# A change to a kernel

A Trainium2 kernel in raw Bass. Each change is traced through the code before it is run; then its result is given, and at the end why.

## The inputs

From the reference program:

~~~python
kernel_name = 'mk_decoder_postln_d4_seqx_r8_5c126a'
~~~

The reference program's inputs, by name, type and shape:

~~~text
x: float32 [8, 128, 128]
ctx_768: float32 [8, 77, 96]
mask_BxS_bf1: bool [8, 128]
mask_BxS2_bf1: bool [8, 77]
L0_attn_Wq: float32 [128, 128]
L0_attn_Wk: float32 [128, 128]
L0_attn_Wv: float32 [128, 128]
L0_xattn_Wq: float32 [128, 1024]
L0_xattn_Wk: float32 [96, 1024]
L0_xattn_Wv: float32 [96, 1024]
L0_xattn_Wo: float32 [1024, 128]
L0_xattn_bo: float32 [128]
L0_ffn_W1: float32 [128, 512]
L0_ffn_b1: float32 [512]
L0_ffn_A1: float32 [3, 128, 8]
L0_ffn_B1: float32 [3, 8, 512]
L0_ffn_R1: float32 [128, 3]
L0_ffn_W2: float32 [512, 128]
L0_ffn_b2: float32 [128]
L0_ffn_A2: float32 [3, 512, 8]
L0_ffn_B2: float32 [3, 8, 128]
L0_ffn_R2: float32 [512, 3]
L1_attn_qkv_w: float32 [384, 128]
L1_attn_qkv_b: float32 [384]
L1_attn_proj_w: float32 [128, 128]
L1_attn_proj_b: float32 [128]
L1_xattn_Wq: float32 [128, 1024]
L1_xattn_Wk: float32 [96, 1024]
L1_xattn_Wv: float32 [96, 1024]
L1_xattn_Wo: float32 [1024, 128]
L1_xattn_bo: float32 [128]
L1_ffn_clip_x: float32 [1]
L1_ffn_clip_down: float32 [1]
L1_ffn_w_gate: float32 [352, 128]
L1_ffn_w_up: float32 [352, 128]
L1_ffn_w_down: float32 [128, 352]
L2_attn_Wq: float32 [128, 128]
L2_attn_Wk: float32 [128, 128]
L2_attn_Wv: float32 [256, 128]
L2_attn_Wg: float32 [256, 128]
L2_attn_Wo: float32 [128, 256]
L2_attn_g_norm_w: float32 [64]
L2_xattn_Wq: float32 [128, 128]
L2_xattn_Wk: float32 [96, 128]
L2_xattn_Wv: float32 [96, 128]
L2_xattn_W_film_in: float32 [128, 256]
L2_xattn_b_film_in: float32 [256]
L2_xattn_W_film_out: float32 [128, 256]
L2_xattn_b_film_out: float32 [256]
L2_xattn_g_norm_in: float32 [128]
L2_xattn_b_norm_in: float32 [128]
L2_xattn_g_norm_out: float32 [128]
L2_xattn_b_norm_out: float32 [128]
L2_xattn_g_ffn: float32 [128]
L2_xattn_b_ffn: float32 [128]
L2_xattn_W1: float32 [128, 512]
L2_xattn_b1: float32 [512]
L2_xattn_W2: float32 [512, 128]
L2_xattn_b2: float32 [128]
L2_xattn_log_dt: float32 [128]
L2_xattn_A_re: float32 [128, 64]
L2_xattn_A_im: float32 [128, 64]
L2_xattn_C_re: float32 [128, 64]
L2_xattn_C_im: float32 [128, 64]
L2_xattn_D_skip: float32 [128]
L2_xattn_mod_gate: float32 []
L2_ffn_Wg: float32 [16, 128]
L2_ffn_We_gate: float32 [16, 64, 128]
L2_ffn_We_up: float32 [16, 64, 128]
L2_ffn_We_down: float32 [16, 128, 64]
L2_ffn_Ws_gate: float32 [256, 128]
L2_ffn_Ws_up: float32 [256, 128]
L2_ffn_Ws_down: float32 [128, 256]
L2_ffn_Wsg: float32 [1, 128]
L3_attn_wq: float32 [128, 128]
L3_attn_wk: float32 [128, 128]
L3_attn_wv: float32 [128, 128]
L3_attn_wo: float32 [128, 128]
L3_xattn_Wq: float32 [128, 512]
L3_xattn_Wk: float32 [96, 512]
L3_xattn_Wv: float32 [96, 512]
L3_xattn_Wo: float32 [512, 128]
L3_xattn_bo: float32 [128]
L3_ffn_W_r: float32 [128, 128]
L3_ffn_W_k: float32 [128, 128]
L3_ffn_W_v: float32 [128, 128]
L3_ffn_mu_r: float32 [128]
L3_ffn_mu_k: float32 [128]
~~~

## The kernel

This version passes the check below. Parts that the changes do not touch are left out, as marked.

~~~python
from contextlib import ExitStack
import concourse.bass as bass
from concourse import mybir
F32 = mybir.dt.float32
ALU = mybir.AluOpType
ACT = mybir.ActivationFunctionType
AX = mybir.AxisListType.X
B, S, D = 8, 128, 128
SK, DC = 77, 96
SLOTS = range(4)
HALVES = B // len(SLOTS)
GH = 8
# ... lines 13 to 33 left out
LATE = {
# ... lines 35 to 38 left out
    "l2x_maskf": (128, 616), "l2x_tmaskf": (128, 8),
    "l2f_wr": (128, 17), "l2f_gate": (128, 1280), "l2f_up": (128, 1280), "l2f_down": (128, 1280),
    "l2f_sel": (17, 1280),
    "l3a_w": (128, 512), "l3a_wv": (128, 128), "l3a_wo": (128, 128), "l3a_cos": (128, 128),
# ... lines 43 to 49 stand in the diff
COL = {n: i for i, n in enumerate([
    "l0x_bo", "l1x_bo", "l3x_bo", "l1a_bp", "clip_x", "clip_down", "g_in", "b_in", "g_ffn", "b_ffn",
    "g_out", "b_out", "b2", "gate", "mu_r", "mu_k", "log_dt", "d_skip"])}
LOAD_ORDER = [
    ["cols", "l0a_w", "ident", "center", "mean", "ones_row"],
    ["l0x_wq", "l0x_wk", "l0x_wv", "l0x_wo"],
    ["l0f_ar1", "l0f_w1", "l0f_b1", "l0f_ar2", "l0f_w2", "l0f_b2"],
# ... lines 57 to 63 stand in the diff
    ["l3x_wq", "l3x_wk", "l3x_wv", "l3x_wo"],
    ["l3f_w"],
]
LOAD_NAMES = ["l0a", "l0x", "l0f", "l1a", "l1x", "l1f", "l2a", "l2x", "l2f", "l3a", "l3x", "l3f"]
LOAD_LAST = ["l2f", "l3a", "l3x", "l3f"]
def st_norm(p):
    return f"pe:{p}cent act:{p}sq pe:{p}var act:{p}lnv act:{p}rstd dve:{p}x".split()
# ... lines 71 to 103 left out
def st_film():
    top = [f"dve:l2x.{n}{r}" for r in range(TOP_K // 8) for n in ("top", "cut")]
    return ["pe:l2x.qk", "pe:l2x.v", "act:l2x.qc", "dve:l2x.kc", "pe:l2x.scores", "dve:l2x.vc", "dve:l2x.scaled",
            "pool:l2x.work", *top, *"""dve:l2x.nmax act:l2x.exp dve:l2x.picked dve:l2x.sum
            dve:l2x.rsum dve:l2x.rmean dve:l2x.probs dve:l2x.mean pe:l2x.meanT act:l2x.meanTc pe:l2x.ct act:l2x.ctc
# ... lines 109 to 115 stand in the diff
    steps = """pe:l2f.route dve:l2f.nmax act:l2f.exp act:l2f.expw dve:l2f.w1 dve:l2f.w dve:l2f.top dve:l2f.two
        dve:l2f.cut dve:l2f.sel dve:l2f.sum dve:l2f.rsum dve:l2f.gates pe:l2f.gT act:l2f.gTc""".split()
    for g in range(5):
        steps += [f"pe:l2f.gu{g}", f"act:l2f.silu{g}", f"dve:l2f.u{g}", f"dve:l2f.hw{g}"]
# ... lines 120 to 129 left out
class Events:
# ... lines 131 to 139 left out
        self.last = {}
    def rank(self, name):
        return self.ranks[name]
    def value(self, eng, n, s):
        return (n + s // 4 * self.total[eng]) * (16 if eng == "sp" else 1)
    def after(self, name, s):
        eng, n = self.where[name]
        return self.sems[eng][s % 4], self.value(eng, n, s)
    def done(self, name, s):
        eng, n = self.where[name]
        assert self.last.get((eng, s), 0) == n - 1, f"{name} is out of order"
        self.last[eng, s] = n
        return self.sems[eng][s % 4], 16 if eng == "sp" else 1
# ... lines 153 to 168 left out
class Memory:
    def __init__(self, nc, ctx):
        def sb(name, shape):
            return ctx.enter_context(nc.sbuf_tensor(name, shape, F32))
# ... lines 173 to 180 left out
        self.toeplitz = self.early[:, :].rearrange("p (d t) -> p d t", d=D)
        self.x_all = sb("x_all", [128, B, S])
        self.ctx_all = sb("ctx_all", [DC, B, SK])
        self.carried = sb("carried", [128, B, 384])
        self.work = sb("work", [128, 4, 3176])
        self.y = HALVES * [sb(f"y{s}", [128, S]) for s in SLOTS]
        self.sq = HALVES * [sb(f"sq{s}", [128, S]) for s in SLOTS]
        self.rstd = HALVES * [sb(f"rstd{s}", [128, S]) for s in SLOTS]
        self.x = [self.x_all[:, b, :] for b in range(B)]
        self.ctx = [self.ctx_all[:, b, :] for b in range(B)]
# ... lines 191 to 203 stand in the diff
        mm, tr = nc.tensor.matmul, nc.tensor.transpose
        V = nc.vector
        G = nc.gpsimd
        ident = W["ident"]
        loaded = {n: ctx.enter_context(nc.semaphore(f"loaded_{n}")) for n in ["inputs", *LOAD_NAMES]}
        count = {n: 16 * len(g) for n, g in zip(LOAD_NAMES, LOAD_ORDER)}
        count["inputs"] = 16 * 2
# ... lines 211 to 217 stand in the diff
        nums = [q.num for v in sems.values() for q in v]
        cleared = range(min(nums), max(nums) + 1)
        assert len(cleared) == len(nums)
        def A(s):
            return M.ps[s][:, 0, :]
        def Bk(s):
            return M.ps[s][:, 1, :]
        def wk(s, a, n, rows=128):
            return M.work[0:rows, s % 4, a:a + n]
        def sm(s, a, n, rows=128):
            return M.small[s][0:rows, a:a + n]
        def bc(ap, shape):
            return ap.broadcast_to(shape)
# ... lines 231 to 240 left out
        def norm_pe(pe, E, s, p, y):
            yield E.rank(p + "cent")
            pe.wait_ge(*E.after(y, s))
            mm(A(s)[:, 0:128], W["center"], M.y[s][:, :], start=True, stop=True).then_inc(*E.done(p + "cent", s))
            yield E.rank(p + "var")
            pe.wait_ge(*E.after(p + "sq", s))
            mm(A(s)[:, 128:256], W["mean"], M.sq[s][:, :], start=True, stop=True).then_inc(*E.done(p + "var", s))
# ... lines 248 to 261 left out
        def l0a_pe(pe, E, s):
# ... lines 263 to 276 left out
            tr(Bk(s)[:, 128:256], wk(s, 384, 128), ident).then_inc(*E.done("l0a.probsT", s))
# ... lines 278 to 281 left out
        def l0a_act(act, E, s):
            yield E.rank("l0a.qkv")
            act.wait_ge(*E.after("l0a.proj", s))
            act_fn(wk(s, 0, 384), A(s)[:, 0:384], ACT.Copy).then_inc(*E.done("l0a.qkv", s))
# ... lines 286 to 291 left out
            act_fn(wk(s, 512, 128), Bk(s)[:, 128:256], ACT.Copy).then_inc(*E.done("l0a.probsTc", s))
        def l0a_dve(dve, E, s):
            yield E.rank("l0a.max")
            dve.wait_ge(*E.after("l0a.logits", s))
            V.tensor_reduce(sm(s, 0, 1), Bk(s)[:, 0:128], AX, ALU.max, negate=True).then_inc(*E.done("l0a.max", s))
# ... lines 297 to 306 left out
        def cross_pe(pe, E, s, p, heads, x):
# ... lines 308 to 356 left out
            pe.wait_ge(*E.after(f"{p}.{heads // GH - 1}.out", s))
# ... lines 358 to 362 left out
        def cross_act(act, E, s, p, heads):
            for g in range(heads // GH):
# ... lines 365 to 367 left out
                act_fn(wk(s, 0, 512), A(s), ACT.Copy).then_inc(*E.done(q + "qc", s))
                yield E.rank(q + "vc")
                act.wait_ge(*E.after(q + "v", s))
                act_fn(wk(s, 1024, 512, SK), A(s)[0:SK, :], ACT.Copy).then_inc(*E.done(q + "vc", s))
# ... lines 372 to 377 left out
                act_fn(wk(s, 0, 512, SK), A(s)[0:SK, :], ACT.Copy).then_inc(*E.done(q + "probsTa", s))
                yield E.rank(q + "out")
                act.wait_ge(*E.after(q + "av", s))
                act_fn(wk(s, 2152 + g * 512, 512), A(s), ACT.Copy).then_inc(*E.done(q + "out", s))
        def cross_dve(dve, E, s, p, heads):
            for g in range(heads // GH):
# ... lines 384 to 391 left out
                V.tensor_reduce(r3(sm(s, 0, GH), 2), scores, AX, ALU.max).then_inc(*E.done(q + "max", s))
# ... lines 393 to 399 left out
                V.tensor_reduce(sm(s, 8, GH), r3(probs, GH), AX, ALU.add).then_inc(*E.done(q + "sum", s))
# ... lines 401 to 418 left out
        def mole_pe(pe, E, s, x):
            if s == 0:
                pe.wait_ge(loaded["l0f"], count["l0f"])
            for k, chunks, at in (("1", 1, 0), ("2", 4, 128)):
# ... lines 423 to 426 left out
                for c in range(chunks):
                    src = M.x[s][:, :] if k == "1" else wk(s, 160 + c * 128, 128)
# ... lines 429 to 432 left out
                tr(Bk(s)[0:25, 256:384], wk(s, 0, 25), ident).then_inc(*E.done(q + "zT", s))
# ... lines 434 to 447 left out
        def mole_act(act, E, s):
            for k in "12":
# ... lines 450 to 457 left out
                act_fn(wk(s, 32, 128, 25), Bk(s)[0:25, 256:384], ACT.Copy).then_inc(*E.done(q + "zTc", s))
# ... lines 459 to 462 left out
        def mole_dve(dve, E, s, x):
            for k in "12":
# ... lines 465 to 469 left out
                V.tensor_reduce(sm(s, 0, 1), gz[:, 24:27], AX, ALU.max, negate=True).then_inc(*E.done(q + "max", s))
# ... lines 471 to 516 left out
        def flow_act(act, E, s):
# ... lines 518 to 532 left out
            act_fn(wk(s, 1152, 256), A(s)[:, 0:256], ACT.Copy).then_inc(*E.done("l1a.kvTc", s))
        def flow_dve(dve, E, s, x):
# ... lines 535 to 542 left out
            V.tensor_reduce(sm(s, 0, 2), r3(wk(s, 0, 256), 2), AX, ALU.add).then_inc(*E.done("l1a.sums", s))
# ... lines 544 to 559 left out
            V.tensor_reduce(sm(s, 4, 2), r3(wk(s, 640, 256), 2), AX, ALU.add).then_inc(*E.done("l1a.sums2", s))
# ... lines 561 to 577 left out
            V.tensor_reduce(sm(s, 8, 1), wk(s, 896, 128), AX, ALU.max, negate=True).then_inc(*E.done("l1a.srcmax", s))
# ... lines 579 to 586 left out
            V.tensor_scalar(sm(s, 10, 1), sm(s, 9, 1), 1.0 / S, None, ALU.mult).then_inc(*E.done("l1a.srcn", s))
# ... lines 588 to 617 left out
        def ffn_up_dve(dve, E, s):
# ... lines 619 to 631 left out
            V.tensor_tensor(M.carried[:, s, :], wk(s, 128, 384), Bk(s)[:, 0:384], ALU.mult).then_inc(*E.done("l1f.h", s))
# ... lines 633 to 658 left out
        def ret_pe(pe, E, s, x):
# ... lines 660 to 668 left out
            mm(Bk(s), M.x[s][:, :], W["l2a_vg"], start=True, stop=True).then_inc(*E.done("l2a.vg", s))
# ... lines 670 to 682 left out
            tr(A(s)[:, 128:256], wk(s, 2432, 128), ident).then_inc(*E.done("l2a.ogT", s))
# ... lines 684 to 688 left out
        def ret_act(act, E, s):
            yield E.rank("l2a.vgc")
            act.wait_ge(*E.after("l2a.vg", s))
            act_fn(wk(s, 768, 512), Bk(s), ACT.Copy).then_inc(*E.done("l2a.vgc", s))
# ... lines 693 to 706 left out
            act_fn(wk(s, 2560, 256), A(s)[:, 0:256], ACT.Copy).then_inc(*E.done("l2a.ogTc", s))
# ... lines 708 to 722 left out
        def ret_dve(dve, E, s, x):
# ... lines 724 to 728 left out
            V.tensor_tensor(wk(s, 1280, 512), A(s), W["l2a_decay"], ALU.mult).then_inc(*E.done("l2a.decayed", s))
            yield E.rank("l2a.ms")
            dve.wait_ge(*E.after("l2a.sq", s))
            V.tensor_reduce(sm(s, 0, 4), r3(wk(s, 1792, 256), 4), AX, ALU.add).then_inc(*E.done("l2a.ms", s))
# ... lines 733 to 744 left out
        def ret_pool(pool, E, s):
# ... lines 746 to 755 left out
            G.tensor_tensor(wk(s, 2048, 256), wk(s, 2048, 256), W["l2a_gn"], ALU.mult).then_inc(*E.done("l2a.gw", s))
        def film_pe(pe, E, s, x):
# ... lines 758 to 762 left out
            mm(A(s)[:, 128:128 + SK], W["l2x_wk"], M.ctx[s][:, :], start=True, stop=True).then_inc(*E.done("l2x.qk", s))
            yield E.rank("l2x.v")
            mm(Bk(s)[0:SK, 0:128], M.ctx[s][:, :], W["l2x_wv"], start=True, stop=True).then_inc(*E.done("l2x.v", s))
# ... lines 766 to 771 left out
            pe.wait_ge(*E.after("l2x.mean", s))
            tr(Bk(s)[0:SK, 128:256], wk(s, 1308, SK), ident).then_inc(*E.done("l2x.meanT", s))
# ... lines 774 to 785 left out
            yield E.rank("l2x.cent")
            mm(Bk(s)[:, 0:128], W["center"], M.x[s][:, :], start=True, stop=True).then_inc(*E.done("l2x.cent", s))
            yield E.rank("l2x.var")
            pe.wait_ge(*E.after("l2x.sq", s))
# ... lines 790 to 796 stand in the diff
            act_fn(wk(s, 0, 128), A(s)[:, 0:128], ACT.Copy).then_inc(*E.done("l2x.qc", s))
            yield E.rank("l2x.exp")
            act.wait_ge(*E.after("l2x.nmax", s))
            for h in range(4):
# ... lines 801 to 804 left out
            act_fn(wk(s, 1385, 128, SK), Bk(s)[0:SK, 128:256], ACT.Copy).then_inc(*E.done("l2x.meanTc", s))
            yield E.rank("l2x.ctc")
            act.wait_ge(*E.after("l2x.ct", s))
            act_fn(wk(s, 1513, 128), Bk(s)[:, 256:384], ACT.Copy).then_inc(*E.done("l2x.ctc", s))
# ... lines 809 to 823 left out
            act.wait_ge(*E.after("l2x.uT", s))
            act_fn(M.carried[:, s, 0:128], A(s)[:, 0:128], ACT.Copy)\
                .then_inc(*E.done("l2x.usave", s))
        def film_dve(dve, E, s):
# ... lines 828 to 839 left out
            V.scalar_tensor_tensor(r3(wk(s, 384, 4 * SK), 4), r3(A(s)[:, 0:4 * SK], 4), 32 ** -0.5,
                                   bc(mask, [128, 4, SK]), ALU.mult, ALU.add).then_inc(*E.done("l2x.scaled", s))
            for r in range(TOP_K // 8):
                yield E.rank(f"l2x.top{r}")
                dve.wait_ge(*E.after("l2x.work" if r == 0 else f"l2x.cut{r - 1}", s))
# ... lines 845 to 863 left out
            V.tensor_reduce(sm(s, 80, 4), r3(wk(s, 1000, 4 * SK), 4), AX, ALU.add).then_inc(*E.done("l2x.sum", s))
# ... lines 865 to 878 left out
            V.tensor_reduce(wk(s, 1308, SK), wk(s, 1000, 4 * SK).rearrange("p (h k) -> p k h", h=4), AX, ALU.add)\
                .then_inc(*E.done("l2x.mean", s))
# ... lines 881 to 885 left out
            V.tensor_scalar(wk(s, 2153, 128), wk(s, 2153, 128), M.col("g_in"), M.col("b_in"), ALU.mult, ALU.add)\
                .then_inc(*E.done("l2x.modm", s))
            yield E.rank("l2x.mod0")
            dve.wait_ge(*E.after("l2x.modm", s))
            dve.wait_ge(*E.after("l2x.filmc", s))
            V.scalar_tensor_tensor(wk(s, 2281, 128), wk(s, 1641, 128), 1.0, wk(s, 2153, 128), ALU.add, ALU.mult)\
# ... lines 892 to 905 stand in the diff
            for j in range(4):
                c = slice(j * 128, j * 128 + 128)
                mm(Bk(s)[:, c], W["l2x_w1"][:, c], wk(s, 640, 128), start=True, stop=False)
                last = mm(Bk(s)[:, c], W["l2x_b1"][:, c], W["ones_row"], start=False, stop=True)
            last.then_inc(*E.done("l2y.w1", s))
            yield E.rank("l2y.w2")
            pe.wait_ge(*E.after("l2y.gelu", s))
# ... lines 913 to 915 left out
            last.then_inc(*E.done("l2y.w2", s))
            yield from norm_pe(pe, E, s, "l2ym.", "l2y.t")
        def film_out_act(act, E, s):
            yield from norm_act(act, E, s, "l2yn.")
            yield E.rank("l2y.gelu")
            act.wait_ge(*E.after("l2y.w1", s))
            act_fn(wk(s, 768, 512), Bk(s), ACT.Gelu).then_inc(*E.done("l2y.gelu", s))
# ... lines 923 to 930 stand in the diff
            V.tensor_tensor(wk(s, 384, 128), wk(s, 384, 128), M.carried[:, s, 256:384], ALU.add)\
                .then_inc(*E.done("l2y.mod", s))
            yield E.rank("l2y.xt")
            dve.wait_ge(*E.after("l2y.mod", s))
            V.tensor_tensor(M.y[s][:, :], wk(s, 384, 128), M.x[s][:, :], ALU.add).then_inc(*E.done("l2y.xt", s))
            yield E.rank("l2yn.x")
            dve.wait_ge(*E.after("l2yn.rstd", s))
            V.tensor_tensor(wk(s, 512, 128), A(s)[:, 0:128], M.rstd[s][:, :], ALU.mult).then_inc(*E.done("l2yn.x", s))
            yield E.rank("l2y.h")
            dve.wait_ge(*E.after("l2yn.x", s))
            V.tensor_scalar(wk(s, 640, 128), wk(s, 512, 128), M.col("g_ffn"), M.col("b_ffn"), ALU.mult, ALU.add)\
                .then_inc(*E.done("l2y.h", s))
            yield E.rank("l2y.t")
            dve.wait_ge(*E.after("l2y.w2", s))
            V.scalar_tensor_tensor(M.y[s][:, :], A(s)[:, 0:128], M.col("b2"), M.y[s][:, :], ALU.add, ALU.add)\
                .then_inc(*E.done("l2y.t", s))
# ... lines 947 to 951 left out
            V.tensor_scalar(wk(s, 512, 128), wk(s, 512, 128), M.col("g_out"), M.col("b_out"), ALU.mult, ALU.add)\
                .then_inc(*E.done("l2y.xg", s))
            yield E.rank("l2y.y")
            dve.wait_ge(*E.after("l2y.xg", s))
            V.tensor_tensor(M.y[s][:, :], wk(s, 512, 128), M.x[s][:, :], ALU.add).then_inc(*E.done("l2y.y", s))
        def moe_pe(pe, E, s, x):
# ... lines 958 to 964 left out
            tr(Bk(s)[0:17, 0:128], sm(s, 44, 17), ident).then_inc(*E.done("l2f.gT", s))
# ... lines 966 to 981 left out
        def moe_act(act, E, s):
# ... lines 983 to 989 left out
            act_fn(wk(s, 0, 128, 17), Bk(s)[0:17, 0:128], ACT.Copy).then_inc(*E.done("l2f.gTc", s))
# ... lines 991 to 994 left out
        def moe_dve(dve, E, s, x):
# ... lines 996 to 1000 left out
            V.tensor_reduce(sm(s, 80, 1), A(s)[:, 0:16], AX, ALU.max, negate=True).then_inc(*E.done("l2f.nmax", s))
# ... lines 1002 to 1022 left out
            V.tensor_reduce(sm(s, 81, 1), sm(s, 44, 16), AX, ALU.add).then_inc(*E.done("l2f.sum", s))
# ... lines 1024 to 1041 left out
        def l3a_pe(pe, E, s, x):
# ... lines 1043 to 1057 left out
            tr(Bk(s)[:, 256:384], wk(s, 896, 128), ident).then_inc(*E.done("l3a.probsT", s))
# ... lines 1059 to 1064 left out
        def l3a_act(act, E, s):
            yield E.rank("l3a.v")
            act.wait_ge(*E.after("l3a.proj", s))
            act_fn(wk(s, 768, 128), Bk(s)[:, 0:128], ACT.Copy).then_inc(*E.done("l3a.v", s))
# ... lines 1069 to 1074 left out
            act_fn(wk(s, 1024, 128), Bk(s)[:, 256:384], ACT.Copy).then_inc(*E.done("l3a.probsTc", s))
            yield E.rank("l3a.out")
            act.wait_ge(*E.after("l3a.av", s))
            act_fn(wk(s, 1152, 128), Bk(s)[:, 384:512], ACT.Copy).then_inc(*E.done("l3a.out", s))
        def l3a_dve(dve, E, s, x):
# ... lines 1080 to 1084 left out
            V.tensor_reduce(sm(s, 0, 1), Bk(s)[:, 128:256], AX, ALU.max).then_inc(*E.done("l3a.max", s))
            yield E.rank("l3a.nmax")
            dve.wait_ge(*E.after("l3a.max", s))
            V.tensor_scalar(sm(s, 1, 1), sm(s, 0, 1), -D ** -0.5, None, ALU.mult).then_inc(*E.done("l3a.nmax", s))
# ... lines 1089 to 1145 left out
        def store_pe(pe, E, s, x):
            yield E.rank("out.T")
            pe.wait_ge(*E.after(x, s))
            tr(A(s)[:, 256:384], M.x[s][:, :], ident).then_inc(*E.done("out.T", s))
        def store_act(act, E, s):
            yield E.rank("out.c")
            act.wait_ge(*E.after("out.T", s))
            act_fn(M.sq[s][:, :], A(s)[:, 256:384], ACT.Copy).then_inc(*E.done("out.c", s))
        def store_sp(sp, E, s):
            yield E.rank("out.stored")
            sp.wait_ge(*E.after("out.c", s))
# ... lines 1157 to 1159 left out
            sp.wait_ge(*E.after("out.stored", s))
        low = sum(c for n, (_, c) in LATE.items() if n.startswith(("l2a", "l2x")))
        T = M.late[:, low:low + sum(LATE[n][1] for g in LOAD_LAST for n in LOAD_ORDER[LOAD_NAMES.index(g)])]
        zpow = T[:, 0:2048].rearrange("p (b c n) -> p b c n", b=16, c=2)
        upow = T[:, 2048:3072].rearrange("p (a c n) -> p a c n", a=8, c=2)
        prod = [T[:, 3072 + 2048 * k:5120 + 2048 * k].rearrange("p (b m) -> p b m", b=16) for k in range(2)]
        q_raw = T[:, 7168:8320]
        T = M.carried[:, :, :].rearrange("p a b -> p (a b)")
# ... lines 1168 to 1174 stand in the diff
            n, clock, pace = [0], [-5.0], [0.5]
            def link(ins):
                n[0] += 1
                ins.then_inc(prep_dve, 1)
                clock[0] += pace[0] if clock[0] >= 0 else 0.01
                stands.append(clock[0])
                yield clock[0]
                dve.wait_ge(prep_dve, n[0])
            yield clock[0]
            tt, ts = V.tensor_tensor, V.tensor_scalar
# ... lines 1185 to 1191 stand in the diff
            yield from link(ts(tmp[:, 2, :], tmp[:, 1, :], 1.0 / TWO_PI, ROUND, ALU.mult, ALU.add))
            yield from link(ts(tmp[:, 2, :], tmp[:, 2, :], ROUND, None, ALU.subtract))
            yield from link(V.scalar_tensor_tensor(tmp[:, 3, :], tmp[:, 2, :], -TWO_PI_HI, tmp[:, 1, :], ALU.mult, ALU.add))
            yield from link(V.scalar_tensor_tensor(tmp[:, 3, :], tmp[:, 2, :], TWO_PI_HI - TWO_PI, tmp[:, 3, :], ALU.mult, ALU.add))
# ... lines 1196 to 1206 left out
            def cmul(out, a, b, m):
# ... lines 1208 to 1212 left out
                yield from link(tt(parts[3], a[1], b[0], ALU.mult))
                tt(out[0], parts[0], parts[1], ALU.subtract)
                yield from link(tt(out[1], parts[2], parts[3], ALU.add))
            def one(v):
# ... lines 1217 to 1228 stand in the diff
            zm = tmp[:, 14:16, :]
            yield from link(ts(zm[:, 0, :], z[:, 0, :], 1.0, None, ALU.subtract))
            yield from link(V.tensor_copy(zm[:, 1, :], z[:, 1, :]))
            yield from cmul(one(tmp[:, 16:18, :]), one(ssm[:, 2:4, :]), one(zm), 1)
            conj = tmp[:, 18:20, :]
            V.tensor_copy(conj[:, 0, :], ssm[:, 0, :])
            ts(conj[:, 1, :], ssm[:, 1, :], -1.0, None, ALU.mult)
            yield from link(tt(tmp[:, 20:22, :], ssm[:, 0:2, :], ssm[:, 0:2, :], ALU.mult))
# ... lines 1237 to 1247 stand in the diff
            yield from link(ts(upow[:, :, 1, :], upow[:, :, 1, :], -1.0, None, ALU.mult))
            marks["upow"] = n[0]
# ... lines 1250 to 1258 stand in the diff
            c = COL["mu_r"]
            ts(M.omu[:, :], W["cols"][:, c:c + 2], -1.0, 1.0, ALU.mult, ALU.add)
            ts(W["l2x_maskf"], M.masks[:, 0:B * SK], 1.0, 1e30, ALU.subtract, ALU.mult)
            yield from link(V.tensor_copy(W["l2x_tmaskf"], M.masks[:, B * SK:]))
# ... lines 1263 to 1281 left out
        def prep_act_steps(act):
            yield -5
            act.wait_ge(loaded["l0a"], count["l0a"])
            act_fn(tmp[:, 39, 0:1], M.col("log_dt"), ACT.Exp).then_inc(prep_act, 1)
            yield -1
            act.wait_ge(prep_dve, marks["angles"])
            act_fn(tmp[:, 5, :], tmp[:, 0, :], ACT.Exp).then_inc(prep_act, 1)
            act_fn(tmp[:, 6, :], tmp[:, 3, :], ACT.Sin).then_inc(prep_act, 1)
            act_fn(tmp[:, 7, :], tmp[:, 4, :], ACT.Sin).then_inc(prep_act, 1)
        def prep_pool_steps(pool):
            for a in range(8):
                yield stands[marks["upow"] + a - 1] - 0.5 * (SUM_PACE if a else 0)
                pool.wait_ge(prep_dve, marks["upow"])
                if a >= 2:
                    pool.wait_ge(prep_dve, marks["upow"] + a - 1)
# ... lines 1297 to 1305 stand in the diff
            ["dve:xmax"])
        with nc.Block() as block:
            @block.vector
            def _(dve):
                def program(s):
                    yield from l0a_dve(dve, E, s)
                    yield from norm_dve(dve, E, s, "n0a.")
                    yield from cross_dve(dve, E, s, "l0x", 16)
                    yield from norm_dve(dve, E, s, "n0x.")
                    yield from mole_dve(dve, E, s, "n0x.x")
                    yield from norm_dve(dve, E, s, "n0f.")
                    yield from flow_dve(dve, E, s, "n0f.x")
                    yield from norm_dve(dve, E, s, "n1a.")
                    yield from cross_dve(dve, E, s, "l1x", 16)
                    yield from norm_dve(dve, E, s, "n1x.")
                    yield E.rank("xmax")
                    dve.wait_ge(*E.after("n1x.x", s))
                    V.tensor_reduce(M.maxima[:, s:s + 1], M.x[s][:, :], AX, ALU.max,
                                    apply_absolute_value=True).then_inc(*E.done("xmax", s))
                E.staggered(dve, program, prep_dve_steps(dve))
            @block.scalar
            def _(act):
                table["exp_ln"] = False
                def program(s):
                    yield from l0a_act(act, E, s)
                    yield from norm_act(act, E, s, "n0a.")
                    yield from cross_act(act, E, s, "l0x", 16)
                    yield from norm_act(act, E, s, "n0x.")
                    yield from mole_act(act, E, s)
                    yield from norm_act(act, E, s, "n0f.")
                    yield from flow_act(act, E, s)
                    yield from norm_act(act, E, s, "n1a.")
                    yield from cross_act(act, E, s, "l1x", 16)
                    yield from norm_act(act, E, s, "n1x.")
                E.staggered(act, program, prep_act_steps(act))
            @block.gpsimd
            def _(pool):
                def program(s):
                    yield from cross_pool(pool, E, s, "l0x", 16)
                    yield from cross_pool(pool, E, s, "l1x", 16)
                E.staggered(pool, program, prep_pool_steps(pool))
            @block.tensor
            def _(pe):
                def program(s):
                    yield from l0a_pe(pe, E, s)
                    yield from norm_pe(pe, E, s, "n0a.", "l0a.y")
                    yield from cross_pe(pe, E, s, "l0x", 16, "n0a.x")
                    yield from norm_pe(pe, E, s, "n0x.", "l0x.y")
                    yield from mole_pe(pe, E, s, "n0x.x")
                    yield from norm_pe(pe, E, s, "n0f.", "l0f.y")
                    yield from flow_pe(pe, E, s, "n0f.x")
                    yield from norm_pe(pe, E, s, "n1a.", "l1a.y")
                    yield from cross_pe(pe, E, s, "l1x", 16, "n1a.x")
                    yield from norm_pe(pe, E, s, "n1x.", "l1x.y")
                E.staggered(pe, program)
            @block.sync
            def _(sp):
                sp.dma_start(ssm, dram["ssm"]).then_inc(ssm_in, 16)
                sp.dma_start(M.x_all[:, :, :], dram["xT"]).then_inc(loaded["inputs"], 16)
                for n, names in zip(LOAD_NAMES, LOAD_ORDER):
                    for w in names if n not in LOAD_LAST else []:
                        sp.dma_start(W[w], dram[w]).then_inc(loaded[n], 16)
                    if n == "l0a":
                        sp.dma_start(M.ctx_all[:, :, :], dram["ctxT"]).then_inc(loaded["inputs"], 16)
                    if n == "l1x":
                        sp.dma_start(M.masks[:, :], dram["masks"]).then_inc(masks_in, 16)
        nc.all_engine_barrier(sems_to_clear=cleared)
        def quant_scale(at, clip, out_at):
            mx, cur = M.maxima, M.small[0]
            dve_step, act_step, pool_step, pe_step = chain
            with nc.Block() as block:
# ... lines 1377 to 1384 stand in the diff
                    if out_at == 16:
                        for v in range(9):
                            last = tr(M.ps[v // 3][:, 0, v % 3 * 128:v % 3 * 128 + 128],
                                      q_raw[:, v * 128:v * 128 + 128], ident)
                        last.then_inc(pe_step, 1)
                @block.scalar
                def _(act):
                    nc.scalar.activation(cur[:, 0:1], M.col(clip), ACT.Exp, scale=-1.0).then_inc(act_step, 1)
                    if out_at == 16:
                        act.wait_ge(pe_step, 1)
                        for k, name in enumerate(("l1f_gateT", "l1f_upT", "l1f_downT")):
                            nc.scalar.activation(W[name], M.ps[k][:, 0, 0:384], ACT.Copy).then_inc(act_step, 1)
                @block.gpsimd
                def _(pool):
                    pool.wait_ge(dve_step, 1)
                    G.partition_all_reduce(cur[:, 2:3], cur[:, 1:2], 128, bass.bass_isa.ReduceOp.max)\
                        .then_inc(pool_step, 1)
                @block.vector
                def _(dve):
                    V.tensor_reduce(cur[:, 1:2], mx[:, at:at + 8], AX, ALU.max).then_inc(dve_step, 1)
                    dve.wait_ge(act_step, 1)
                    V.tensor_scalar(cur[:, 3:4], cur[:, 0:1], 1.0, None, ALU.add).then_inc(dve_step, 1)
                    dve.wait_ge(dve_step, 2)
                    V.reciprocal(cur[:, 4:5], cur[:, 3:4]).then_inc(dve_step, 1)
                    dve.wait_ge(dve_step, 3)
                    dve.wait_ge(pool_step, 1)
                    V.tensor_scalar(mx[:, out_at:out_at + 1], cur[:, 2:3], cur[:, 4:5], 1.0 / QMAX, ALU.mult, ALU.mult)\
                        .then_inc(dve_step, 1)
                    dve.wait_ge(dve_step, 4)
                    V.reciprocal(mx[:, out_at + 1:out_at + 2], mx[:, out_at:out_at + 1]).then_inc(dve_step, 1)
            nc.all_engine_barrier(sems_to_clear=cleared)
        quant_scale(0, "clip_x", 16)
        E = Events(sems, SKEW["B"], st_ffn_up())
        with nc.Block() as block:
            @block.sync
            def _(sp):
                for n in LOAD_LAST:
                    for w in LOAD_ORDER[LOAD_NAMES.index(n)]:
                        sp.dma_start(W[w], dram[w]).then_inc(loaded[n], 16)
            @block.tensor
            def _(pe):
                def program(s):
                    yield from ffn_up_pe(pe, E, s)
                E.staggered(pe, program)
            @block.scalar
            def _(act):
                table["exp_ln"] = False
                def program(s):
                    yield from ffn_up_act(act, E, s)
                E.staggered(act, program)
            @block.vector
            def _(dve):
                def program(s):
                    yield from ffn_up_dve(dve, E, s)
                E.staggered(dve, program)
        nc.all_engine_barrier(sems_to_clear=cleared)
        quant_scale(8, "clip_down", 18)
        E = Events(sems, SKEW["C"], st_ffn_down(), st_norm("n1f."), st_ret(), st_norm("n2a."),
                   st_film())
        with nc.Block() as block:
            @block.tensor
            def _(pe):
                def program(s):
                    yield from ffn_down_pe(pe, E, s)
                    yield from norm_pe(pe, E, s, "n1f.", "l1f.y")
                    yield from ret_pe(pe, E, s, "n1f.x")
                    yield from norm_pe(pe, E, s, "n2a.", "l2a.y")
                    yield from film_pe(pe, E, s, "n2a.x")
                E.staggered(pe, program)
            @block.scalar
            def _(act):
                table["exp_ln"] = False
                def program(s):
                    yield from norm_act(act, E, s, "n1f.")
                    yield from ret_act(act, E, s)
                    yield from norm_act(act, E, s, "n2a.")
                    yield from film_act(act, E, s)
                E.staggered(act, program)
            @block.vector
            def _(dve):
                def program(s):
                    yield from ffn_down_dve(dve, E, s)
                    yield from norm_dve(dve, E, s, "n1f.")
                    yield from ret_dve(dve, E, s, "n1f.x")
                    yield from norm_dve(dve, E, s, "n2a.")
                    yield from film_dve(dve, E, s)
                E.staggered(dve, program)
            @block.gpsimd
            def _(pool):
                def program(s):
                    yield from ret_pool(pool, E, s)
                    yield from film_pool(pool, E, s)
# ... lines 1477 to 1497 stand in the diff
            st_norm("n3a."), st_cross("l3x", 8), st_norm("n3x."), st_mixffn(), st_norm("n3f."), st_store())
        with nc.Block() as block:
            @block.tensor
            def _(pe):
                def program(s):
                    yield from film_out_pe(pe, E, s)
                    yield from norm_pe(pe, E, s, "n2x.", "l2y.y")
                    yield from moe_pe(pe, E, s, "n2x.x")
                    yield from norm_pe(pe, E, s, "n2f.", "l2f.y")
                    yield from l3a_pe(pe, E, s, "n2f.x")
                    yield from norm_pe(pe, E, s, "n3a.", "l3a.y")
                    yield from cross_pe(pe, E, s, "l3x", 8, "n3a.x")
                    yield from norm_pe(pe, E, s, "n3x.", "l3x.y")
                    yield from mixffn_pe(pe, E, s)
                    yield from norm_pe(pe, E, s, "n3f.", "l3f.y")
                    yield from store_pe(pe, E, s, "n3f.x")
                E.staggered(pe, program)
            @block.scalar
            def _(act):
                table["exp_ln"] = False
                def program(s):
                    yield from film_out_act(act, E, s)
                    yield from norm_act(act, E, s, "n2x.")
                    yield from moe_act(act, E, s)
                    yield from norm_act(act, E, s, "n2f.")
                    yield from l3a_act(act, E, s)
                    yield from norm_act(act, E, s, "n3a.")
                    yield from cross_act(act, E, s, "l3x", 8)
                    yield from norm_act(act, E, s, "n3x.")
                    yield from mixffn_act(act, E, s)
                    yield from norm_act(act, E, s, "n3f.")
                    yield from store_act(act, E, s)
                E.staggered(act, program)
            @block.vector
            def _(dve):
                def program(s):
                    yield from film_out_dve(dve, E, s)
                    yield from norm_dve(dve, E, s, "n2x.")
                    yield from moe_dve(dve, E, s, "n2x.x")
                    yield from norm_dve(dve, E, s, "n2f.")
                    yield from l3a_dve(dve, E, s, "n2f.x")
                    yield from norm_dve(dve, E, s, "n3a.")
                    yield from cross_dve(dve, E, s, "l3x", 8)
                    yield from norm_dve(dve, E, s, "n3x.")
                    yield from mixffn_dve(dve, E, s, "n3x.x")
                    yield from norm_dve(dve, E, s, "n3f.")
                E.staggered(dve, program)
            @block.gpsimd
            def _(pool):
                def program(s):
                    yield from rotate_pool(pool, E, s, "l3a.")
                    yield from cross_pool(pool, E, s, "l3x", 8)
                E.staggered(pool, program)
            @block.sync
            def _(sp):
                def program(s):
                    yield from store_sp(sp, E, s)
                E.staggered(sp, program)
        nc.all_engine_barrier(sems_to_clear=cleared)
# ... lines 1557 to 1563 stand in the diff
    ang = (np.arange(S, dtype=f)[None, :] * np.tile(inv, 8)[:, None]).astype(f)
    sign = np.tile(np.repeat(np.array([-1, 1], f), 16), 4)[:, None]
    c["l2a_cos"], c["l2a_sin"] = np.cos(ang), np.sin(ang) * sign
    diff = np.arange(S)[None, :] - np.arange(S)[:, None]
# ... lines 1568 to 1581 left out
def lay_out(np, a):
# ... lines 1583 to 1585 left out
        return np.concatenate(ws, axis=1)
# ... lines 1587 to 1626 left out
    col = {"l0x_bo": "L0_xattn_bo", "l1x_bo": "L1_xattn_bo", "l3x_bo": "L3_xattn_bo", "l1a_bp": "L1_attn_proj_b",
# ... lines 1628 to 1635 left out
def kernel(**inputs):
# ... lines 1637 to 1639 left out
    nc = bacc.Bacc("TRN2", target_bir_lowering=False, num_devices=1)
    arrays = lay_out(np, {k: np.asarray(v) for k, v in inputs.items()})
    arrays.update(constants(np))
    arrays = {k: np.ascontiguousarray(v) for k, v in arrays.items()}
# ... lines 1644 to 1650 stand in the diff
~~~

## The check

Each version is built for the chip and then run in the instruction-level simulator with its race detector on. The run must end, and the outputs must be finite and agree with the reference within bounds. A version can fail by a data race, a semaphore race, a deadlock, NaN or inf, wrong values, a read of memory that it has not written, or a refusal by the build. The simulator fills memory that was never written with NaN and refuses most reads of bytes that still belong to an earlier tile. The race detector takes semaphore waits and drains, with what follows from them, as order. Queue order serves between TensorE's matmuls and transposes, except in the row-tile case below; on another engine it does not order a compute instruction's write after an earlier compute instruction's read, whatever the distance. It also counts as data races, when nothing orders them, two engines on one PSUM bank and 32-partition quadrant, reads included; two matmuls from different row tiles of one tiling mode into one bank and quadrant; and two Pool instructions in which different Q7 cores both read or both write the same 16 partitions, the cores being counted from each operand's start partition. A wait on an engine's compute instruction covers its earlier compute instructions. Most reads of SBUF or PSUM bytes last written under another tensor's name are refused, padding included.

## Change 1, to the kernel above

~~~diff
--- before.py
+++ after.py
@@ -43,7 +43,7 @@
     "l3a_sin": (128, 128),
     "l3x_wq": (128, 512), "l3x_wk": (96, 512), "l3x_wv": (96, 512), "l3x_wo": (128, 512),
     "l3f_w": (128, 384),
-    "ident": (128, 128), "anti": (128, 128), "center": (128, 128), "mean": (128, 128),
+    "ident": (128, 128), "center": (128, 128), "mean": (128, 128),
     "ones_row": (1, 128), "cols": (128, 24), "heads": (128, 4), "l1f_downT": (128, 384),
 }
 ON_CHIP = {"l1f_gateT", "l1f_upT", "l1f_downT", "l2x_maskf", "l2x_tmaskf"}
@@ -57,7 +57,7 @@
     ["l1a_w", "l1a_wp", "l1a_brow", "l1a_block"],
     ["l1x_wq", "l1x_wk", "l1x_wv", "l1x_wo"],
     ["l1f_gate", "l1f_up", "l1f_down"],
-    ["heads", "anti", "l2a_w", "l2a_vg", "l2a_wo", "l2a_cos", "l2a_sin", "l2a_decay", "l2a_gn"],
+    ["heads", "l2a_w", "l2a_vg", "l2a_wo", "l2a_cos", "l2a_sin", "l2a_decay", "l2a_gn"],
     ["l2x_wq", "l2x_wk", "l2x_wv", "l2x_film", "l2x_filmb", "l2x_w1", "l2x_b1", "l2x_w2"],
     ["l2f_wr", "l2f_gate", "l2f_up", "l2f_down", "l2f_sel"],
     ["l3a_w", "l3a_wv", "l3a_wo", "l3a_cos", "l3a_sin"],
@@ -109,7 +109,7 @@
             pe:l2x.film act:l2x.filmc pe:l2x.cent act:l2x.sq pe:l2x.var act:l2x.lnv act:l2x.rstd
             dve:l2x.x1 dve:l2x.modm dve:l2x.mod0 dve:l2x.mod pe:l2x.uT act:l2x.usave""".split()]
 def st_film_out():
-    return """pe:l2y.yT dve:l2y.modm dve:l2y.mod dve:l2y.xt""".split() + st_norm("l2yn.") \
+    return """dve:l2y.modm dve:l2y.mod dve:l2y.xt""".split() + st_norm("l2yn.") \
         + "dve:l2y.h pe:l2y.w1 act:l2y.gelu pe:l2y.w2 dve:l2y.t".split() + st_norm("l2ym.") \
         + ["dve:l2y.xg", "dve:l2y.y"]
 def st_moe():
@@ -191,13 +191,13 @@
         self.small = HALVES * [sb(f"small{s}", [128, 96]) for s in SLOTS]
         self.eps = sb("eps", [128, 4])
         self.maxima = sb("maxima", [128, 2 * B + 16])
-        self.krev = sb("krev", [128, 256])
+        self.taps = sb("taps", [128, 256])
         self.omu = sb("omu", [128, 2])
         self.masks = ctx.enter_context(nc.sbuf_tensor("masks", [128, B * SK + B], mybir.dt.uint8))
         self.ps = HALVES * [ctx.enter_context(nc.psum_tensor(f"ps{s}", [128, 2, 512], F32)) for s in SLOTS]
     def col(self, name):
         return self.w["cols"][:, COL[name]:COL[name] + 1]
-def build(nc, dram, out, krev_dram):
+def build(nc, dram, out, taps_dram):
     with ExitStack() as ctx:
         M = Memory(nc, ctx)
         W = M.w
@@ -211,7 +211,8 @@
         ssm_in = ctx.enter_context(nc.semaphore("ssm_in"))
         masks_in = ctx.enter_context(nc.semaphore("masks_in"))
         prep_dve, prep_act, prep_pool = (ctx.enter_context(nc.semaphore(f"prep_{e}")) for e in ("dve", "act", "pool"))
-        krev_stored = ctx.enter_context(nc.semaphore("krev_stored"))
+        taps_stored = ctx.enter_context(nc.semaphore("taps_stored"))
+        y_back = ctx.enter_context(nc.semaphore("y_back"))
         toeplitz_loaded = ctx.enter_context(nc.semaphore("toeplitz_loaded"))
         sems = {e: [ctx.enter_context(nc.semaphore(f"{e}_done{s}")) for s in SLOTS]
                 for e in ("pe", "act", "dve", "pool", "sp")}
@@ -790,7 +791,7 @@
             mm(Bk(s)[:, 128:256], W["mean"], M.sq[s][:, :], start=True, stop=True).then_inc(*E.done("l2x.var", s))
             yield E.rank("l2x.uT")
             pe.wait_ge(*E.after("l2x.mod", s))
-            tr(A(s)[:, 0:128], wk(s, 2281, 128), ident).then_inc(*E.done("l2x.uT", s))
+            tr(A(s)[:, 0:128], wk(s, 2409, 128), ident).then_inc(*E.done("l2x.uT", s))
         def film_act(act, E, s):
             yield E.rank("l2x.qc")
             act.wait_ge(*E.after("l2x.qk", s))
@@ -892,14 +893,13 @@
                 .then_inc(*E.done("l2x.mod0", s))
             yield E.rank("l2x.mod")
             dve.wait_ge(*E.after("l2x.mod0", s))
-            V.tensor_tensor(wk(s, 2281, 128), wk(s, 2281, 128), wk(s, 1769, 128), ALU.add).then_inc(*E.done("l2x.mod", s))
+            V.tensor_tensor(wk(s, 2409, 128)[:, ::-1], wk(s, 2281, 128), wk(s, 1769, 128), ALU.add)\
+                .then_inc(*E.done("l2x.mod", s))
         def film_pool(pool, E, s):
             yield E.rank("l2x.work")
             pool.wait_ge(*E.after("l2x.scaled", s))
             G.tensor_copy(wk(s, 692, 4 * SK), wk(s, 384, 4 * SK)).then_inc(*E.done("l2x.work", s))
         def film_out_pe(pe, E, s):
-            yield E.rank("l2y.yT")
-            mm(A(s)[:, 0:128], M.carried[:, s, 0:128], W["anti"], start=True, stop=True).then_inc(*E.done("l2y.yT", s))
             yield from norm_pe(pe, E, s, "l2yn.", "l2y.xt")
             yield E.rank("l2y.w1")
             pe.wait_ge(*E.after("l2y.h", s))
@@ -923,8 +923,8 @@
             yield from norm_act(act, E, s, "l2ym.")
         def film_out_dve(dve, E, s):
             yield E.rank("l2y.modm")
-            dve.wait_ge(*E.after("l2y.yT", s))
-            V.scalar_tensor_tensor(wk(s, 384, 128), M.carried[:, s, 128:256], 1.0, A(s)[:, 0:128], ALU.add, ALU.mult)\
+            V.scalar_tensor_tensor(wk(s, 384, 128), M.carried[:, s, 128:256], 1.0, M.carried[:, s, 0:128],
+                                   ALU.add, ALU.mult)\
                 .then_inc(*E.done("l2y.modm", s))
             yield E.rank("l2y.mod")
             dve.wait_ge(*E.after("l2y.modm", s))
@@ -1168,7 +1168,7 @@
         ssm = T[:, 0:256].rearrange("p (v n) -> p v n", v=4)
         tmp = T[:, 256:256 + 2560].rearrange("p (v n) -> p v n", n=64)
         chain = [sems[e][0] for e in ("dve", "act", "pool", "pe")]
-        START, SUM_PACE = 4, 8
+        START, SUM_PACE = 10, 8
         marks = {}
         stands = []
         def prep_dve_steps(dve):
@@ -1185,7 +1185,7 @@
             V.memset(M.eps[:, 0:1], LN_EPS)
             V.memset(M.eps[:, 2:3], -FLOW_EPS)
             V.memset(M.eps[:, 3:4], 0.0)
-            yield from link(V.memset(M.krev[:, 128:256], 0.0))
+            yield from link(V.memset(M.taps[:, 0:127], 0.0))
             dve.wait_ge(ssm_in, 16)
             dve.wait_ge(prep_act, 1)
             yield from link(ts(tmp[:, 0:2, :], ssm[:, 0:2, :], tmp[:, 39, 0:1], None, ALU.mult))
@@ -1217,12 +1217,12 @@
                 return v[:, 0:1, :], v[:, 1:2, :]
             def many(v, m):
                 return tuple(bc(q, [128, m, 64]) for q in one(v))
-            V.memset(zpow[:, 15, 0, :], 1.0)
-            yield from link(V.memset(zpow[:, 15, 1, :], 0.0))
+            V.memset(zpow[:, 0, 0, :], 1.0)
+            yield from link(V.memset(zpow[:, 0, 1, :], 0.0))
             base, spare = z, tmp[:, 10:12, :]
             for m in (1, 2, 4, 8):
-                old = zpow[:, 16 - m:16, :, :]
-                new = zpow[:, 16 - 2 * m:16 - m, :, :]
+                old = zpow[:, 0:m, :, :]
+                new = zpow[:, m:2 * m, :, :]
                 yield from cmul((new[:, :, 0, :], new[:, :, 1, :]), (old[:, :, 0, :], old[:, :, 1, :]), many(base, m), m)
                 yield from cmul(one(spare), one(base), one(base), 1)
                 base, spare = spare, (base if m > 1 else tmp[:, 12:14, :])
@@ -1237,11 +1237,11 @@
             yield from cmul(one(tmp[:, 22:24, :]), one(tmp[:, 16:18, :]), one(conj), 1)
             yield from link(tt(tmp[:, 24, :], tmp[:, 20, :], tmp[:, 21, :], ALU.add))
             yield from link(V.reciprocal(tmp[:, 24, :], tmp[:, 24, :]))
-            yield from link(V.scalar_tensor_tensor(upow[:, 7, :, :], tmp[:, 22:24, :], 2.0, bc(tmp[:, 24:25, :], [128, 2, 64]),
+            yield from link(V.scalar_tensor_tensor(upow[:, 0, :, :], tmp[:, 22:24, :], 2.0, bc(tmp[:, 24:25, :], [128, 2, 64]),
                                         ALU.mult, ALU.mult))
             for m in (1, 2, 4):
-                old = upow[:, 8 - m:8, :, :]
-                new = upow[:, 8 - 2 * m:8 - m, :, :]
+                old = upow[:, 0:m, :, :]
+                new = upow[:, m:2 * m, :, :]
                 yield from cmul((new[:, :, 0, :], new[:, :, 1, :]), (old[:, :, 0, :], old[:, :, 1, :]), many(base, m), m)
                 yield from cmul(one(spare), one(base), one(base), 1)
                 base, spare = spare, base
@@ -1250,9 +1250,9 @@
             pace[0] = SUM_PACE
             for a in range(8):
                 dve.wait_ge(prep_pool, a + 1)
-                yield from link(V.tensor_reduce(M.krev[:, 16 * a:16 * a + 16], prod[a % 2], AX, ALU.add))
-            yield from link(tt(M.krev[:, 127:128], M.krev[:, 127:128], M.col("d_skip"), ALU.add))
-            marks["krev"] = n[0]
+                yield from link(V.tensor_reduce(M.taps[:, 127 + 16 * a:143 + 16 * a], prod[a % 2], AX, ALU.add))
+            yield from link(tt(M.taps[:, 127:128], M.taps[:, 127:128], M.col("d_skip"), ALU.add))
+            marks["taps"] = n[0]
             pace[0] = 1
             yield clock[0] + 1
             dve.wait_ge(masks_in, 16)
@@ -1297,9 +1297,9 @@
                 u = upow[:, a, :, :].rearrange("p c n -> p (c n)").rearrange("p (a m) -> p a m", a=1)
                 G.tensor_tensor(prod[a % 2], zpow[:, :, :, :].rearrange("p b c n -> p b (c n)"),
                                 bc(u, [128, 16, 128]), ALU.mult).then_inc(prep_pool, 1)
-            yield stands[marks["krev"] - 1]
-            pool.wait_ge(prep_dve, marks["krev"])
-            pool.dma_start(krev_dram, M.krev[:, :]).then_inc(krev_stored, 16)
+            yield stands[marks["taps"] - 1]
+            pool.wait_ge(prep_dve, marks["taps"])
+            pool.dma_start(taps_dram, M.taps[:, :]).then_inc(taps_stored, 16)
         E = Events(sems, SKEW["A"],
             st_l0a(), st_norm("n0a."), st_cross("l0x", 16), st_norm("n0x."), st_mole(),
             st_norm("n0f."), st_flow(), st_norm("n1a."), st_cross("l1x", 16), st_norm("n1x."),
@@ -1377,8 +1377,8 @@
                 @block.sync
                 def _(sp):
                     if out_at == 18:
-                        sp.wait_ge(krev_stored, 16)
-                        src = bass.AP(krev_dram.tensor, 0, [[1, 128], [256, 128], [1, 128]])
+                        sp.wait_ge(taps_stored, 16)
+                        src = bass.AP(taps_dram.tensor, 0, [[1, 128], [256, 128], [1, 128]])
                         sp.dma_start(M.toeplitz, src).then_inc(toeplitz_loaded, 16)
                 @block.tensor
                 def _(pe):
@@ -1477,21 +1477,37 @@
                 E.staggered(pool, program)
         nc.all_engine_barrier(sems_to_clear=cleared)
         dve_step, act_step, pool_step, pe_step = chain
+        y_rows = M.work[:, :, :].rearrange("p a b -> p (a b)")[:, 0:32 * S]
         with nc.Block() as block:
             @block.tensor
             def _(pe):
                 pe.wait_ge(toeplitz_loaded, 16)
-                for bank in range(2):
-                    for d in range(64 * bank, 64 * bank + 64):
-                        last = mm(M.ps[0][:, bank, d % 64 * B:d % 64 * B + B], M.toeplitz[:, d, :],
-                                  M.carried[:, :, d], start=True, stop=True)
+                for bank in range(8):
+                    for j in range(4):
+                        for g in range(4):
+                            d = 32 * g + 4 * bank + j
+                            last = mm(M.ps[bank // 2][32 * g:32 * g + B, bank % 2, j * 128:j * 128 + 128],
+                                      M.carried[:, :, d], M.toeplitz[:, d, :], start=True, stop=True)
                     last.then_inc(pe_step, 1)
             @block.vector
             def _(dve):
-                for bank in range(2):
+                for bank in range(0, 8, 2):
                     dve.wait_ge(pe_step, bank + 1)
-                    V.tensor_copy(M.carried[:, :, 64 * bank:64 * bank + 64],
-                                  M.ps[0][:, bank, :].rearrange("p (d b) -> p b d", b=B)).then_inc(dve_step, 1)
+                    V.tensor_copy(y_rows[:, bank * 512:bank * 512 + 512], M.ps[bank // 2][:, 0, :]).then_inc(dve_step, 1)
+            @block.scalar
+            def _(act):
+                for bank in range(1, 8, 2):
+                    act.wait_ge(pe_step, bank + 1)
+                    nc.scalar.activation(y_rows[:, bank * 512:bank * 512 + 512], M.ps[bank // 2][:, 1, :], ACT.Copy)\
+                        .then_inc(act_step, 1)
+            @block.sync
+            def _(sp):
+                sp.wait_ge(dve_step, 4)
+                sp.wait_ge(act_step, 4)
+                for g in range(4):
+                    sp.dma_start(M.carried[32 * g:32 * g + 32, :, 0:S].rearrange("d b t -> b d t"),
+                                 y_rows[32 * g:32 * g + B, :].rearrange("b (d t) -> b d t", d=32)).then_inc(y_back, 16)
+                sp.wait_ge(y_back, 16 * 4)
         nc.all_engine_barrier(sems_to_clear=cleared)
         E = Events(sems, SKEW["E"],
             st_film_out(), st_norm("n2x."), st_moe(), st_norm("n2f."), st_l3a(),
@@ -1557,7 +1573,7 @@
 def constants(np):
     f = np.float32
     eye = np.eye(128, dtype=f)
-    c = {"ident": eye, "anti": eye[::-1], "center": eye - f(1 / 128), "mean": np.full((128, 128), 1 / 128, f),
+    c = {"ident": eye, "center": eye - f(1 / 128), "mean": np.full((128, 128), 1 / 128, f),
          "ones_row": np.ones((1, 128), f), "heads": np.kron(np.eye(4, dtype=f), np.ones((32, 1), f)),
          "l1a_block": np.kron(np.eye(16, dtype=f), np.ones((8, 8), f))}
     inv = (1.0 / 10000.0 ** (np.arange(0, 32, 2, dtype=f) / f(32))).astype(f)
@@ -1644,7 +1660,7 @@
     dram = {k: nc.dram_tensor("in_" + k, v.shape, mybir.dt.from_np(v.dtype), kind="ExternalInput").ap()
             for k, v in arrays.items()}
     out = nc.dram_tensor("out", (B, S, D), F32, kind="ExternalOutput").ap()
-    krev_dram = nc.dram_tensor("krev_by_row", (128, 256), F32, kind="Internal").ap()
-    build(nc, dram, out, krev_dram)
+    taps_dram = nc.dram_tensor("kernel_by_row", (128, 256), F32, kind="Internal").ap()
+    build(nc, dram, out, taps_dram)
     r = run(nc, [{"in_" + k: v for k, v in arrays.items()}], core_ids=[0])
     return r.results[0]["out"]
~~~

### Trace

1. The diff, hunk by hunk.
 - `anti` leaves LATE, LOAD_ORDER and `constants`, and `pe:l2y.yT` leaves the step list.
 - `krev` becomes `taps`, [128, 256]. The DRAM tensor and semaphore are renamed, and `y_back` is added.
 - `l2x.mod` writes `wk(s, 2409, 128)[:, ::-1]`, and `l2x.uT` transposes that.
 - `film_out` loses its PE step, and `l2y.modm` reads `carried[:, s, 0:128]`.
 - START goes from 4 to 10.
 - The memset covers `taps[:, 0:127]`; `zpow` and `upow` grow upward; the reductions land at `127 + 16 * a`.
 - The convolution uses eight banks of `ps[0..3]`, two evacuating engines, `y_rows` in `work`, and four DMAs into `carried`.

2. `anti`: its uses are `W["anti"]` in `l2y.yT` and the load list, and both go. `count` is computed from `len(g)`, so the l2a target drops by 16 with the load. `LOAD_LAST` excludes l2a, so `low` and T both shrink consistently with the region sum. Closed.

3. Powers. The seed is `zpow[:, 0]` = 1. For m=1, `old` is 0:1 and `new` is 1:2; for m=8 they are 0:8 and 8:16. So entry b holds z^b. `upow[:, 0]` is seeded and doubles through m=4 into 4:8, with base z^16 first. Entry a belongs to tap block 16a. Old and new ranges do not overlap. The product for a uses `prod[a % 2]`, and from a=2 Pool waits for `marks["upow"] + a - 1`, the reduction a-2. That count is unchanged, because the number of links is unchanged. Closed.

4. Columns of `taps`.
 - Memset: 0 to 126.
 - Reduction a=0: `127 + 0` to 142. a=3: 175 to 190. a=7: `127 + 112` = 239 up to, not including, `143 + 112` = 255, so 239 to 254.
 - The skip term rewrites 127.
 - The union is 0 to 254. Who writes column 255? The tensor is new under this name, so unmodified left-out lines cannot write `M.taps`. No changed line names column 255.
 The old code wrote 0:128 by reductions and 128:256 by memset, all 256 columns.

5. Who reads column 255? `pool.dma_start(taps_dram, M.taps[:, :])` reads all 256 columns on every partition. The wait on `marks["taps"]` orders the 255 written columns, but column 255 has no writer. The source therefore contains 128 fp32 words never written. The read does not depend on schedule.

6. Does the stale column reach the arithmetic? The source pattern `[[1, 128], [256, 128], [1, 128]]` touches row d at offset p + t, at most 127 + 127 = 254. Column 255 is not fetched back, so NaN would not enter the output. The store itself is still a read of memory the kernel never wrote, which the check names as a failure.

7. Convolution arithmetic. Stationary `carried[:, :, d]` is [128, 8], moving `toeplitz[:, d, :]` is [128, 128]. With the reversed write, `carried[p]` = u[127-p]. The output is the sum of u[127-p] times taps[p+t], whose tap index is t - (127-p). That is causal convolution in forward time order, so dropping `anti` is right.

8. Reversed write: 2409 to 2536 fits in 3176. It does not overlap the input at 2281 to 2408. One earlier use there is `l2a.ogT` reading from 2432. DVE reaches `l2x.mod` only after waits on later PE work through the film chain. Closed.

9. PSUM placement. d = 32g + 4·bank + j: bank 0 gives 0, 32, 64, 96 for j=0, and bank 7, j=3, g=3 gives 127. Outputs start at partitions 0, 32, 64, 96, which are column tiles, all in row tile 0. The Trainium skill's TensorE tiling section lets the output start partition choose the column tile. Different column tiles may share a bank. Each matmul is a single start/stop group, so cleared bits harm nothing. `last` carries the increment, and matmuls complete in order, so pe_step = bank + 1 covers the bank.

10. Evacuation. DVE takes banks 0, 2, 4, 6 and ACT takes 1, 3, 5, 7. Each gives four increments, matching the SP waits of 4. No two engines share a bank at once. The copies also read rows such as 8 to 31; were those written? Phase C wrote full A and B banks under the same `ps` names: `l2a.decayed` reads all of `A(s)` and `l2a.vg` fills `Bk(s)`. Closed.

11. The return DMAs. Source g is `y_rows[32g:32g+8]`, local d = 4·bank + j at d·128, which matches. The destination is `carried[32g:32g+32, :, 0:S].rearrange("d b t -> b d t")`, so b leads and the partition axis is dim 1. The Trainium skill's DMA page warns that an SBUF pattern whose later dim steps partitions mis-addresses on the chip, and that the compiler rejects only the plain transposed form. Whether this three-dimensional form counts as that is not settled by the printed lines. It remains a possible build refusal. In a flat reading the values land at the right places. Old PE reads are ordered: act_step 4 follows pe_step 8. `y_back` reaches 64 with four DMAs of 16, and SP waits for 64 before the barrier.

12. `l2y.modm` now has no wait of its own. For s below 4 the barrier orders `carried`. For s of 4 and up it writes `wk(s, 384, 128)` in a reused slot. DVE's own `n3f.x` of the earlier sequence waited on the norm chain, which followed the mixffn PE and ACT work. `store` uses x, A and sq only, not `work`. `carried[:, s, 0:128]` has no other writer in phase E among the printed lines. Closed as far as they show.

13. START: its use is left out. The printed prep steps protect data by semaphores, not by clock values.

14. Weighing. The read of `taps` column 255 is certain on every schedule and happens in phase A, before the convolution. The transposed destination could be met earlier, at the build, but the refusal is only possible. The forecast is a refused read of never-written memory at the Pool DMA.

Verdict before the run: it reads memory that it has not written, or goes out of bounds (chance of passing: 14 in 100).

### Result

The version was refused by the build.

~~~text
AssertionError: Cannot rearrange SBTensorHandle or PSumTensorHandle across different partitions
  line 1664, in kernel: build(nc, dram, out, taps_dram)
  line 1503, in build: @block.sync
  line 1508, in _: sp.dma_start(M.carried[32 * g:32 * g + 32, :, 0:S].rearrange("d b t -> b d t"),
~~~

## Trying a fix

Step 11 named this refusal as possible: line 1508's `rearrange("d b t -> b d t")` moves SBUF partition axis `d` behind `b`. The reordering belongs on a DRAM tensor, reloaded with partitions leading. Step 5's unwritten `taps` column 255 would fail next, so the memset covers the whole tensor.

~~~diff
--- before.py
+++ after.py
@@ -198,5 +198,5 @@
     def col(self, name):
         return self.w["cols"][:, COL[name]:COL[name] + 1]
-def build(nc, dram, out, taps_dram):
+def build(nc, dram, out, taps_dram, y_dram):
     with ExitStack() as ctx:
         M = Memory(nc, ctx)
@@ -1186,5 +1186,5 @@
             V.memset(M.eps[:, 2:3], -FLOW_EPS)
             V.memset(M.eps[:, 3:4], 0.0)
-            yield from link(V.memset(M.taps[:, 0:127], 0.0))
+            yield from link(V.memset(M.taps[:, :], 0.0))
             dve.wait_ge(ssm_in, 16)
             dve.wait_ge(prep_act, 1)
@@ -1506,7 +1506,9 @@
                 sp.wait_ge(act_step, 4)
                 for g in range(4):
-                    sp.dma_start(M.carried[32 * g:32 * g + 32, :, 0:S].rearrange("d b t -> b d t"),
+                    sp.dma_start(y_dram[32 * g:32 * g + 32, :, :].rearrange("d b t -> b d t"),
                                  y_rows[32 * g:32 * g + B, :].rearrange("b (d t) -> b d t", d=32)).then_inc(y_back, 16)
                 sp.wait_ge(y_back, 16 * 4)
+                sp.dma_start(M.carried[:, :, 0:S], y_dram).then_inc(y_back, 16)
+                sp.wait_ge(y_back, 16 * 5)
         nc.all_engine_barrier(sems_to_clear=cleared)
         E = Events(sems, SKEW["E"],
@@ -1662,5 +1664,6 @@
     out = nc.dram_tensor("out", (B, S, D), F32, kind="ExternalOutput").ap()
     taps_dram = nc.dram_tensor("kernel_by_row", (128, 256), F32, kind="Internal").ap()
-    build(nc, dram, out, taps_dram)
+    y_dram = nc.dram_tensor("y_by_channel", (128, B, S), F32, kind="Internal").ap()
+    build(nc, dram, out, taps_dram, y_dram)
     r = run(nc, [{"in_" + k: v for k, v in arrays.items()}], core_ids=[0])
     return r.results[0]["out"]
~~~

Both SBUF patterns now lead with partitions, and only DRAM is reordered. The wait for 64 precedes the reload, the wait for 80 precedes the barrier, and every `taps` column is written before its store. No SBUF is added. The remaining risk is a fault that the refusal hid, most likely in the column-tiled matmuls, the reversed write, or slot reuse at `l2y.modm`, whose ordering rests partly on left-out lines. Chance of passing: 76 in 100.

The patched version passed the check.

The run confirms that the patched version builds and passes the check; it was not run on a chip. The patch cures the refusal. It gives up the direct return into `carried`, which becomes a DRAM store, a wait and a reload. The wider memset was not tested alone, so that column 255 would have failed next is not proven; narrowing the Pool store to 255 columns is another place to mend it. The forecast's ordering at `l2y.modm` rests partly on left-out lines.

## Why change 1 failed

The deciding rule is the library's own: a handle in SBUF or PSUM may not be rearranged across partitions. The Trainium skill's DMA page gives a reason that fits, that the partition is taken from dim 0 only. Before the change no such view was needed: `tensor_copy` evacuated through `"p (d b) -> p b d"`, with `p` in front, and the `l2y.yT` matmul brought channels onto partitions.

On a chip. The build refuses this version, so no program exists and nothing reaches a chip.

The trace in hindsight. Step 11 quoted the right warning but left the point as "a possible build refusal", and step 14 ranked it below the `taps` read. Three printed things argued against the view: `carried` is `[128, B, 384]`, the pattern makes `b` lead, and the page says that the partition comes from dim 0. The other printed SBUF rearranges, such as `"p a b -> p (a b)"`, keep the partition axis first. Even had the view been built, the page's rule would have sent the data to wrong bytes on a chip, so "In a flat reading the values land at the right places" closed nothing.

Steps 4 and 5 count correctly: columns 0 to 254 are written and the store reads 256. The failing version never reached a simulator, so that read's refusal was not run. It was the likely next failure, and the patched version removes it by clearing all of `taps`.

Step 2 is wrong in a detail that does not bear on the failure. It says that `low` and T both shrink. `low` sums only the names in `LATE` that start with `l2a` or `l2x`, and the length of T sums only the groups in `LOAD_LAST`. `anti` is in neither sum, so `low` and the length of T stay as they were.

To carry over. When a change adds a rearranged view of an SBUF or PSUM tensor, for a DMA or for any other instruction, check that the partition axis is still first. A view that moves it back, as "d b t -> b d t" does, should be counted as a build refusal. The exchange can be made on the DRAM side, with a semaphore wait between store and load, by separate DMAs that each keep partitions in front, or by a matmul, as the kernel before the change did.
